# A change to a kernel

A Trainium2 kernel in Tile. Each change is traced through the code before it is run; then its result is given, and at the end why.

## The inputs

The reference program's inputs, by name, type and shape:

~~~text
x: float32 [3327, 64]
adj: float32 [3327, 3327]
L0_gnn_W1: float32 [64, 64]
L0_gnn_wih1: float32 [192, 64]
L0_gnn_whh1: float32 [192, 64]
L0_gnn_bih1: float32 [192]
L0_gnn_bhh1: float32 [192]
L0_gnn_W2: float32 [64, 64]
L0_gnn_wih2: float32 [192, 64]
L0_gnn_whh2: float32 [192, 64]
L0_gnn_bih2: float32 [192]
L0_gnn_bhh2: float32 [192]
L1_gnn_weight: float32 [64, 64]
L1_gnn_bias: float32 [64]
L2_gnn_W0: float32 [64, 64]
L2_gnn_b0: float32 [64]
L2_gnn_W1: float32 [64, 64]
L2_gnn_b1: float32 [64]
L2_gnn_W2: float32 [64, 64]
L2_gnn_b2: float32 [64]
L3_gnn_W: float32 [2, 128, 64]
~~~

## The kernel

This version passes the check below.

~~~python
from collections import deque
from contextlib import ExitStack
import concourse.bass as bass
import concourse.tile as tile
from concourse import mybir
from concourse.masks import make_identity
from concourse._compat import with_exitstack
F32 = mybir.dt.float32
BF16 = mybir.dt.bfloat16
I16 = mybir.dt.int16
AF = mybir.ActivationFunctionType
ALU = mybir.AluOpType
AX = mybir.AxisListType
N, D = 3327, 64
P = 128
NB = 13
NQ = 2 * NB
HALF = NB * P
NP = 2 * HALF
CH = [(0, 3), (3, 6), (6, 9), (9, 13), (3, 5), (5, 6)]
NC = 4
PARTS = (4, 5)
CWM = 512
GROUPS = [(0, 1), (2, 3)]
GWM = 7 * P
EPS = 1e-5
TWO7 = float(2 ** 7)
TWO27 = float(2 ** 27)
CAP = 100.0
BITS = (CAP - 128.0) * TWO7
W1, IH1, HH1, W2, IH2, HH2 = 0, 1, 4, 7, 8, 11
WL1, WL2, WL3 = 14, 15, 18
NW = 22
BI1, BH1, BI2, BH2, BL1 = 0, 3, 6, 9, 12
NBIAS = 13
PLAIN, RANKED, SQUARED = range(3)
KIND = [PLAIN, PLAIN, RANKED, SQUARED, SQUARED, SQUARED, PLAIN, PLAIN]
COUNT = -1
NBUF = 20
LOAD = 44
PREPARE = 6
MASK = 24
EXPAND = 3
RESERVE = 3
SPECIAL = None
STREAM_US = 0.86
def chunk_of(b):
    return next(c for c, (b0, b1) in enumerate(CH[:NC]) if b0 <= b < b1)
def sources_of(*chunks):
    return [s * NB + b for c in chunks for s in range(2) for b in range(*CH[c])]
def upper(n):
    return slice(n * D, (n + 1) * D)
@with_exitstack
def kernel_body(
    ctx: ExitStack,
    tc: tile.TileContext,
    x: bass.AP,
    adjT: bass.AP,
    weights: bass.AP,
    bias_cols: bass.AP,
    bias_rows: bass.AP,
    out: bass.AP,
):
    nc = tc.nc
    const = ctx.enter_context(tc.tile_pool(name="const", bufs=1))
    feat = ctx.enter_context(tc.tile_pool(name="feat", bufs=2))
    work = ctx.enter_context(tc.tile_pool(name="work", bufs=4))
    psum = ctx.enter_context(tc.tile_pool(name="psum", bufs=1, space=bass.MemoryType.PSUM))
    ET = mybir.EngineType
    ctx.enter_context(tc.manual_schedule(engines={ET.PE, ET.DVE, ET.Activation, ET.Pool, ET.SP}))
    xs = const.tile([P, NB, 2, D], F32, name="xs")
    for g0, g1 in (CH[0], (CH[0][1], NB)):
        nc.sync.dma_start(out=xs[:, g0:g1], in_=x[:, g0:g1])
    slots = [const.tile([P, 2, GWM], F32, name=f"adj{i}") for i in range(NBUF)]
    mhalf = const.tile([P, 8], F32, name="mhalf")
    nc.gpsimd.memset(mhalf, -0.5)
    bd = const.tile([P, 4, P], F32, name="bd")
    cells = const.tile([P, 2, 2, 4, D], F32, name="cells")
    stage = const.tile([P, 7 * D + NBIAS], F32, name="stage")
    w3 = const.tile([P, 2, 2, D], F32, name="w3")
    both = [const.tile([P, 2, (b1 - b0) * P], F32, name=f"both{c}") for c, (b0, b1) in enumerate(CH[:NC])]
    both += [both[1][:, :, (CH[c][0] - CH[1][0]) * P:(CH[c][1] - CH[1][0]) * P] for c in PARTS]
    bcol = const.tile([P, NBIAS], F32, name="bcol")
    brow = const.tile([P, 4, D], F32, name="brow")
    ident = const.tile([P, P], F32, name="ident")
    make_identity(nc, ident)
    tri = const.tile([P, P], BF16, name="tri")
    behind = const.tile([P, NQ - 1 + D], BF16, name="behind")
    bitsb = const.tile([P, 1], F32, name="bitsb")
    totals = [const.tile([P, sum(CH[c][1] - CH[c][0] for c in g) * P], BF16, name=f"totals{i}")
              for i, g in enumerate(GROUPS)]
    lastw = [const.tile([P, sum(CH[c][1] - CH[c][0] for c in g) * P], I16, name=f"lastw{i}")
             for i, g in enumerate(GROUPS)]
    lasty = const.tile([P, 2, 3, D], BF16, name="lasty")
    bsum = const.tile([P, 2, 2], F32, name="bsum")
    nc.gpsimd.memset(behind, 0.0)
    nc.gpsimd.memset(behind[:, 0:NQ], 1.0)
    nc.gpsimd.affine_select(out=behind[:, NQ - 1:NQ], in_=behind[:, NQ - 1:NQ], pattern=[[0, 1]],
                            compare_op=ALU.is_gt, fill=0.0, base=2 - P, channel_multiplier=1)
    def load_cell(cell):
        nc.sync.dma_start(out=stage[upper(0), :7 * D].rearrange("p (w f) -> p w f", f=D),
                          in_=weights[:, (W1, W2)[cell]:(W1, W2)[cell] + 7])
        if cell == 0:
            nc.sync.dma_start(out=stage[upper(0), 7 * D:], in_=bias_cols)
    def unfold_cell(cell):
        n = 3 * D + (NBIAS if cell == 0 else 0)
        i, ps = take()
        for h in range(2):
            nc.tensor.matmul(ps[upper(h), :n], ident[:, :D], stage[:, 4 * D:4 * D + n], start=True, stop=True)
        v = ps[:, :3 * D].rearrange("p (g f) -> p g f", f=D)
        for h in range(2):
            nc.vector.tensor_copy(cells[upper(1 - h), cell, h, 0:3], v[upper(1 - h)])
        if cell == 0:
            nc.vector.tensor_copy(bcol, ps[:, 3 * D:n])
        give(i)
    def fold_cell(cell):
        i, ps = take()
        for n in range(2):
            for h in range(2):
                nc.tensor.matmul(ps[upper(h), upper(n)], stage[:, :D], ident[:, :D], start=True, stop=True)
        tr = work.tile([P, P], F32, name="t2")
        nc.scalar.copy(tr, ps[:, :P])
        give(i)
        yield 1.0
        i, ps = take()
        mm(ps[:, :3 * D], tr, stage[:, D:4 * D])
        v = ps[:, :3 * D].rearrange("p (g f) -> p g f", f=D)
        for h in range(2):
            nc.vector.tensor_copy(cells[upper(h), cell, h, 0:2], v[upper(h), 0:2])
            nc.vector.tensor_copy(cells[upper(h), cell, h, 3], v[upper(h), 2])
        give(i)
    ahead = {}
    rooms = [None, None]
    def ahead_of_cell(c):
        finish(c)
        g = c // 2
        if rooms[g] is None:
            rooms[g] = Mask(sum(width(ch) for ch in GROUPS[g]))
        w0 = (CH[c][0] - CH[GROUPS[g][0]][0]) * P
        ahead[c] = rooms[g].view.rearrange("p s w -> p (s w)").bitcast(F32)[:, w0:w0 + width(c)]
        i, ps = take()
        for s in range(2):
            nc.tensor.matmul(ps[upper(1 - s), :width(c)], cells[:, 0, s, 2, :], both[c][:, s], start=True, stop=True)
        nc.scalar.copy(ahead[c], ps[:, :width(c)])
        give(i)
    def more_constants():
        nc.gpsimd.memset(stage, 0.0)
        nc.gpsimd.memset(cells, 0.0)
        for c in range(NC):
            for h in range(2):
                nc.gpsimd.memset(both[c][upper(h), h], 0.0)
        nc.gpsimd.memset(bd, 0.0)
        yield 5.0
        load_cell(0)
        yield 20.0
        unfold_cell(0)
        yield 1.0
        full = work.tile([P, P], BF16, name="t2")
        nc.gpsimd.memset(full, -TWO7)
        nc.gpsimd.affine_select(out=tri, in_=full, pattern=[[-1, P]], compare_op=ALU.is_gt, fill=0.0,
                                base=0, channel_multiplier=1)
        nc.gpsimd.affine_select(out=tri, in_=tri, pattern=[[-1, P]], compare_op=ALU.not_equal, fill=TWO7 * TWO7,
                                base=0, channel_multiplier=1)
        nc.gpsimd.memset(tri[:, P - 1:P], 0.0)
        nc.gpsimd.memset(bitsb, BITS)
        nc.gpsimd.memset(lasty, 0.0)
        wide = work.tile([P, P], F32, name="t2")
        nc.gpsimd.memset(wide, 0.0)
        for i, (bi, bh) in enumerate(((BI1, BH1), (BI2, BH2))):
            nc.vector.tensor_add(bsum[:, i], bcol[:, bi:bi + 2], bcol[:, bh:bh + 2])
        nc.vector.tensor_scalar(wide[0:D], wide[0:D], bcol[0:D, BL1:BL1 + 1], None, op0=ALU.add)
        yield 3.0
        i, ps = take()
        mm(ps[:, :D], wide, ident[:, :D])
        nc.vector.tensor_copy(brow[:, 3], ps[:, :D])
        give(i)
        yield 1.0
        yield from fold_cell(0)
        for c in range(NC):
            yield 1.0
            ahead_of_cell(c)
        yield 50.0
        load_cell(1)
        yield 20.0
        unfold_cell(1)
        yield from fold_cell(1)
        yield 30.0
        for h in range(2):
            nc.sync.dma_start(out=bd[upper(h), :, upper(h)], in_=weights[:, WL1:WL3])
            for i in range(2):
                nc.sync.dma_start(out=w3[upper(h), :, i], in_=weights[:, WL3 + (h + i) % 2:NW:2])
        yield 5.0
        nc.sync.dma_start(
            out=brow[:, 0:3],
            in_=bass.AP(tensor=bias_rows.tensor, offset=bias_rows.offset, ap=[[0, P], [D, 3], [1, D]]),
        )
    def blocks(c):
        return CH[c][1] - CH[c][0]
    def width(c):
        return blocks(c) * P
    def mm(out, lhsT, rhs, start=True, stop=True):
        for h in range(2):
            hs = slice(h * D, (h + 1) * D)
            nc.tensor.matmul(out[hs], lhsT[:, hs], rhs, start=start, stop=stop)
    idle_sums, idle_temps = deque(range(4)), deque(range(4, 8))
    banks = [psum.tile([P, CWM], F32, name=f"sum{i}") for i in range(4)]
    banks += [psum.tile([P, CWM], F32, name=f"temp{i}") for i in range(4)]
    released = [0] * 8
    def take(sums=False, either=True):
        either = either and not sums
        pool = idle_sums if sums else idle_temps
        if either and idle_sums and (not pool or released[idle_sums[0]] < released[pool[0]]):
            pool = idle_sums
        for c in list(tasks):
            if not pool and c not in running:
                advance(c)
        i = pool.popleft()
        return i, banks[i]
    def give(i):
        released[i] = max(released) + 1
        (idle_sums if i < 4 else idle_temps).append(i)
    def nodes(c):
        return feat.tile([P, blocks(c), 2, D], F32, name=f"y{c}")
    def flat(t):
        return t.rearrange("p b s d -> p b (s d)")
    def groups(t):
        return t.rearrange("p b s d -> p (b s) d")
    def xchunk(c):
        return xs[:, CH[c][0]:CH[c][1]]
    def view(ps, c):
        return ps[:, :width(c)].rearrange("p (b f) -> p b f", f=P)
    tasks = {}
    running = set()
    def advance(c):
        running.add(c)
        try:
            tasks[c][1] = next(tasks[c][0])
        except StopIteration:
            del tasks[c]
        running.discard(c)
    def begin(c, task):
        finish(c)
        tasks[c] = [task, 0.0]
        advance(c)
    def finish(c):
        while c in tasks:
            advance(c)
    def later_task(us, task):
        yield us
        yield from task
    def spend(us):
        for c in list(tasks):
            if c in tasks and c not in running:
                tasks[c][1] -= us
                if tasks[c][1] <= 0:
                    advance(c)
    y = [[None] * NC for _ in range(8)]
    after = [None] * 8
    sums = {}
    dead = deque(range(NBUF))
    class Tile:
        def __init__(self, q, g, in_place, early=False):
            self.q, self.g, self.in_place, self.early, self.uses = q, g, in_place, early, 0
            self.b0 = CH[GROUPS[g][0]][0]
            self.w = sum(width(c) for c in GROUPS[g])
            self.slot = self.mask = None
            self.squares = set()
        def cols(self, c):
            w0 = (CH[c][0] - self.b0) * P
            return slice(w0, w0 + width(c))
        def load(self):
            self.slot = dead.popleft()
            w0 = self.b0 * P
            nc.sync.dma_start(out=slots[self.slot][:, :, :self.w],
                              in_=adjT[self.q * P:(self.q + 1) * P, :].rearrange(
                                  "p (s w) -> p s w", s=2)[:, :, w0:w0 + self.w])
        def view(self, *c):
            return slots[self.slot][:, :, self.cols(*c) if c else slice(0, self.w)]
        def used(self):
            self.uses -= 1
            if self.uses == 0:
                dead.append(self.slot)
    spare = deque()
    class Mask:
        def __init__(self, w):
            if not spare:
                i = dead.popleft()
                spare.extend([(i, 0), (i, 1)])
            self.at = spare.popleft()
            i, h = self.at
            both = slots[i].bitcast(BF16).rearrange("p s w -> p (s w)")
            self.view = both[:, h * 2 * GWM:h * 2 * GWM + 2 * w].rearrange("p (s w) -> p s w", s=2)
        def free(self):
            i, h = self.at
            if (i, 1 - h) in spare:
                spare.remove((i, 1 - h))
                dead.append(i)
            else:
                spare.append(self.at)
    def square(sq, v, turn):
        if turn % 3 or any(ch in tasks or (2, ch) in sums for ch in range(NC)):
            nc.scalar.activation(sq, v, AF.Square)
        else:
            nc.vector.tensor_tensor(sq, v, v, ALU.mult)
    def prepare(k, c, t):
        if t is SPECIAL:
            return
        kind = KIND[k] if k != COUNT else COUNT
        if kind in (RANKED, COUNT) and t.mask is None:
            make_mask(t, kind)
        if kind == SQUARED and t.in_place and c not in t.squares:
            t.squares.add(c)
            square(t.view(c), t.view(c), t.q + c)
    pieces = deque()
    def make_mask(t, kind):
        t.mask = Mask(t.w)
        rows = P - 1 if kind == RANKED else P
        def piece(half):
            nc.vector.tensor_scalar(t.mask.view[:rows, half], t.view()[:rows, half], 0.0, None, op0=ALU.not_equal)
            if half == 0 and kind == RANKED:
                for ch in GROUPS[t.g]:
                    finish(("count", ch))
                nc.gpsimd.dma_start(out=t.mask.view[P - 1:P], in_=totals[t.g][t.q:t.q + D + 1:D, :])
            if half == 1:
                t.used()
        pieces.extend([(t, 0, piece), (t, 1, piece)])
    def mask_pieces(n=0, t=None):
        while pieces and (n > 0 or any(u is t for u, _, _ in pieces)):
            _, half, piece = pieces.popleft()
            piece(half)
            n -= 1
    def expand(k, c, t):
        if k == COUNT:
            return None
        w = width(c)
        if t is SPECIAL:
            g = c // 2
            w0 = (CH[c][0] - CH[GROUPS[g][0]][0]) * P
            finish(NC + 1 + g)
            return lastw[g][:, w0:w0 + w].bitcast(BF16)
        if KIND[k] == PLAIN or (KIND[k] == SQUARED and t.in_place):
            return t.view(c)
        if KIND[k] == SQUARED:
            room = Mask(t.w)
            wide = room.view.rearrange("p s w -> p (s w)").bitcast(F32)[:, :2 * w].rearrange("p (s w) -> p s w", s=2)
            square(wide, t.view(c), t.q + c)
            squared[k, c, t] = room
            return wide
        wide = work.tile([P, 2, CWM], I16, name="e", bufs=4)[:, :, :w]
        mask_pieces(t=t)
        for s in range(2):
            i, ps = take()
            mm(ps[:, :w], tri, t.mask.view[:, s, t.cols(c)])
            own = chunk_of(t.q % NB) in GROUPS[t.g]
            busy = any((k - 1, ch) in sums for ch in GROUPS[t.g])
            if t.g == 1 and not own and any(y[3][ch] is None for ch in GROUPS[0]):
                on_vector = s and c == GROUPS[1][1]
            else:
                on_vector = s and (own if t.g == 0 and (own or busy) else c == GROUPS[t.g][1] or t.g == 1 and not own)
            if on_vector:
                nc.vector.tensor_scalar(wide[:, s], ps[:, :w], BITS, 0.0, op0=ALU.add, op1=ALU.max)
            else:
                nc.scalar.activation(wide[:, s], ps[:, :w], AF.Relu, bias=bitsb)
            give(i)
        spend(STREAM_US * w / CWM * 0.5)
        if c == GROUPS[t.g][1]:
            t.mask.free()
        return wide.bitcast(BF16)
    counts = {}
    squared = {}
    def count(t, first, last):
        mask_pieces(t=t)
        for c in GROUPS[t.g]:
            w = width(c)
            if first:
                counts[c] = take(either=False)
            for s in range(2):
                nc.tensor.matmul(counts[c][1][s * D:(s + 1) * D, :w], behind[:, NQ - 1 - t.q:NQ - 1 - t.q + D],
                                 t.mask.view[:, s, t.cols(c)], start=first, stop=last)
            spend(STREAM_US * w / CWM * 0.25)
            if last:
                begin(("count", c), count_done(c))
        t.mask.free()
    def count_done(c):
        g = c // 2
        w = width(c)
        w0 = (CH[c][0] - CH[GROUPS[g][0]][0]) * P
        i, ps = counts.pop(c)
        yield 0.8
        nc.scalar.copy(totals[g][:, w0:w0 + w], ps[:, :w])
        give(i)
    def last_sources(g):
        w = sum(width(c) for c in GROUPS[g])
        w0 = CH[GROUPS[g][0]][0] * P
        room = Mask(w)
        v = room.view.rearrange("p s w -> p (s w)").bitcast(F32)
        nc.gpsimd.memset(v, 0.0)
        yield 4.0
        rows = adjT.rearrange("(q p) (s n) -> q p s n", p=P, s=2)
        for s in range(2):
            nc.sync.dma_start(out=v[s * D:s * D + NQ], in_=rows[:, P - 1, s, w0:w0 + w])
        yield 12.0
        nc.vector.tensor_scalar(v, v, 0.0, 129.0 * TWO7, op0=ALU.not_equal, op1=ALU.mult)
        for c in GROUPS[g]:
            finish(("count", c))
        yield 1.0
        nc.vector.scalar_tensor_tensor(v, totals[g], -TWO7, v, op0=ALU.mult, op1=ALU.add)
        yield 1.5
        nc.scalar.activation(lastw[g], v, AF.Relu, bias=bitsb)
        room.free()
    def propagate(k, c, t, rhs, first, last):
        if k == COUNT:
            count(t, first, last)
            return
        w = width(c)
        if first:
            sums[k, c] = [take(sums=True) for _ in range(2 if k == 7 and c == PARTS[1] else 1)]
            sums[k, c] = [sums[k, c][0], sums[k, c][-1]]
        acc = sums[k, c]
        if t is SPECIAL:
            for ch in range(NC):
                if ch != c:
                    finish(ch)
            terms = [[lasty[:, h, i, :] for h in range(2)] for i in range(3)]
            rhs = [rhs, rhs]
        else:
            s, b = divmod(t.q, NB)
            cs = chunk_of(b)
            if y[k][cs] is None:
                finish(cs)
            terms = [[yk[:, b - CH[cs][0], s, :]] * 2 for yk in (y[k][cs] if KIND[k] == RANKED else [y[k][cs]])]
            rhs = [rhs[:, h, :] for h in range(2)]
            if KIND[k] != RANKED:
                t.used()
            if (k, c, t) in squared:
                squared.pop((k, c, t)).free()
        for n, yq in enumerate(terms):
            for h in range(2):
                nc.tensor.matmul(acc[h][1][h * D:(h + 1) * D, :w], yq[h], rhs[h], start=first and n == 0,
                                 stop=last and n == len(terms) - 1)
        if t is not SPECIAL and t.early and t.mask is None:
            make_mask(t, RANKED)
        spend(STREAM_US * w / CWM * (0.75 if KIND[k] == RANKED else 1.0))
        if last:
            begin(c, after[k](c, sums.pop((k, c))))
    units = []
    def put(k, c, t):
        units.append((k, c, t))
        if k == COUNT or KIND[k] != RANKED or c == GROUPS[t.g][0]:
            t.uses += 1
    class Counting:
        def __init__(self, g, lag):
            self.g, self.lag, self.waiting = g, lag, deque()
        def add(self, t):
            self.waiting.append(t)
            if len(self.waiting) > self.lag:
                self.next()
        def next(self):
            put(COUNT, self.g, self.waiting.popleft())
        def rest(self):
            while self.waiting:
                self.next()
    def alone(g, k, sweep, lag=None, parts=False):
        tiles = [Tile(q, g, KIND[k] == SQUARED) for q in sources_of(*range(NC))]
        counting = Counting(g, lag)
        chunks = (GROUPS[g][0], *PARTS) if parts else GROUPS[g]
        for t in tiles[:NQ - sweep]:
            for c in chunks:
                put(k, c, t)
            if lag is not None:
                counting.add(t)
        for c in chunks:
            for t in tiles[NQ - sweep:]:
                put(k, c, t)
                if lag is not None and c == GROUPS[g][0]:
                    counting.add(t)
        counting.rest()
    def joint(g, k, sweep, later, keep, lag=None):
        a, b = GROUPS[g]
        in_place = KIND[k] != PLAIN and KIND[k + 1] == SQUARED
        early = (KIND[k], KIND[k + 1]) == (PLAIN, RANKED)
        waiting = deque()
        counting = Counting(g, lag)
        def both(t):
            for c in (a, b):
                put(k, c, t)
            if lag is not None:
                counting.add(t)
        def second(n):
            for _ in range(n):
                if waiting:
                    t = waiting.popleft()
                    for c in (a, b):
                        put(k + 1, c, t)
        for q in sources_of(*GROUPS[1 - g]):
            t = Tile(q, g, in_place, early)
            both(t)
            waiting.append(t)
            if len(waiting) > later:
                second(1)
        own = [[Tile(q, g, in_place, early) for q in sources_of(c)] for c in (a, b)]
        all_own = own[0] + own[1]
        for n, t in enumerate(all_own[:-sweep]):
            both(t)
            second(len(waiting) + n + 1 > later if early else min(2, len(waiting) - keep))
        counting.rest()
        for c in (a, b):
            for t in all_own[-sweep:]:
                put(k, c, t)
                if lag is not None and c == a:
                    counting.add(t)
            if KIND[k] == RANKED:
                units.append((k, c, SPECIAL))
        counting.rest()
        second(len(waiting))
        for t in own[0]:
            for c in (a, b):
                put(k + 1, c, t)
        for c in (a, b):
            for t in own[1]:
                put(k + 1, c, t)
            if KIND[k + 1] == RANKED:
                units.append((k + 1, c, SPECIAL))
    def is_masked(k, c, t):
        return k != COUNT and KIND[k] == RANKED and t is not SPECIAL and not t.early and t.mask is None
    def run():
        total = {}
        for k, c, t in units:
            total[k, c] = total.get((k, c), 0) + 1
        done = {}
        loaded, masked, prepared, expanded = 0, 0, 0, deque()
        for i, (k, c, t) in enumerate(units):
            while loaded < len(units) and loaded < i + LOAD:
                u = units[loaded][2]
                if u is not SPECIAL and u.slot is None:
                    if len(dead) <= RESERVE and loaded > i + EXPAND:
                        break
                    u.load()
                loaded += 1
            while masked < min(loaded, i + MASK):
                if is_masked(*units[masked]):
                    if not spare and len(dead) <= RESERVE + 1:
                        break
                    make_mask(units[masked][2], RANKED)
                masked += 1
            while prepared < min(loaded, i + PREPARE):
                prepare(*units[prepared])
                prepared += 1
            while len(expanded) < min(EXPAND + 1, len(units) - i):
                assert prepared > i + len(expanded)
                expanded.append(expand(*units[i + len(expanded)]))
            if k != 2:
                mask_pieces(1 + len(pieces) // 6)
            elif not (c in GROUPS[0] and (t is SPECIAL or chunk_of(t.q % NB) in GROUPS[0])):
                mask_pieces(1)
            elif i % 3 == 0 and all(y[2][ch] is not None for ch in GROUPS[0]):
                mask_pieces(1)
            n = done[k, c] = done.get((k, c), 0) + 1
            propagate(k, c, t, expanded.popleft(), n == 1, n == total[k, c])
    def evacuate(acc, c, busy=False):
        m = work.tile([P, CWM], F32, name="t2")[:, :width(c)]
        if c % 2 or busy:
            nc.scalar.copy(m, acc[0][1][:, :width(c)])
        else:
            nc.vector.tensor_copy(m, acc[0][1][:, :width(c)])
        give(acc[0][0])
        return m
    def dense_to_nodes(ft, w, c):
        i, ps = take()
        v = view(ps, c)
        for b in range(blocks(c)):
            mm(v[:, b, :], ft[:, b * P:(b + 1) * P], bd[:, w - WL1, :])
        return i, v
    def stacked_to_nodes(c, w):
        i, ps = take()
        v = view(ps, c)
        for b in range(blocks(c)):
            for s in range(2):
                for n in range(2):
                    nc.tensor.matmul(v[upper(n), b, upper(s)], both[c][:, s, b * P + n * D:b * P + (n + 1) * D], w(s),
                                     start=True, stop=True)
        return i, v
    def transpose_to_nodes(ft, c):
        i, ps = take()
        v = view(ps, c)
        for b in range(blocks(c)):
            for s in range(2):
                mm(v[:, b, upper(s)], ft[:, b * P:(b + 1) * P], ident[:, upper(1 - s)])
        return i, v
    def transpose_to_features(h, c):
        i, ps = take()
        for b in range(blocks(c)):
            for s in range(2):
                nc.tensor.matmul(ps[upper(1 - s), b * P:(b + 1) * P], h[:, b, s, :], ident, start=True, stop=True)
        for s in range(2):
            nc.scalar.copy(both[c][upper(1 - s), s], ps[upper(1 - s), :width(c)])
        give(i)
    def transpose_on_vector(h, c):
        for s in range(2):
            to = both[c][:, s].rearrange("p (b q n) -> p b q n", q=4, n=32)
            for q in range(4):
                for f in range(2):
                    at = (1 - s) * D + f * 32
                    nc.vector.transpose(to[at:at + 32, :, q], h[q * 32:(q + 1) * 32, :, s, f * 32:(f + 1) * 32])
                if q % 2:
                    yield 1.5
    def evacuate_stacked(acc, c):
        nc.scalar.copy(both[c][upper(0), 0], acc[0][1][upper(0), :width(c)])
        nc.vector.tensor_copy(both[c][upper(1), 1], acc[1][1][upper(1), :width(c)])
        for i in {acc[0][0], acc[1][0]}:
            give(i)
    def layernorm_relu(h, c, scale=None, pace=1.0, squares_on_scalar=False):
        n = 2 * blocks(c)
        v = groups(xchunk(c))
        st = work.tile([P, 4, 8], F32, name="st", bufs=4)
        xc = work.tile([P, 8, D], F32, name="t2")
        nc.vector.tensor_reduce(st[:, 0, :n], v, AX.X, ALU.add)
        nc.vector.tensor_scalar(st[:, 1, :n], st[:, 0, :n], 1.0 / D, None, op0=ALU.mult)
        nc.vector.tensor_tensor(xc[:, :n], v, st[:, 1, :n, None].to_broadcast([P, n, D]), ALU.subtract)
        yield 1.5 * pace
        if squares_on_scalar:
            nc.scalar.activation(groups(h), xc[:, :n], AF.Square)
        else:
            nc.vector.tensor_tensor(groups(h), xc[:, :n], xc[:, :n], ALU.mult)
        nc.vector.tensor_reduce(st[:, 2, :n], groups(h), AX.X, ALU.add)
        nc.vector.tensor_scalar(st[:, 2, :n], st[:, 2, :n], 1.0 / D, EPS, op0=ALU.mult, op1=ALU.add)
        yield 1.5 * pace
        nc.gpsimd.tensor_tensor(st[:, 3, :n], st[:, 2, :n], mhalf[:, :n], ALU.pow)
        yield 1.5 * pace
        if scale is not None:
            nc.vector.tensor_scalar(st[:, 3, :n], st[:, 3, :n], scale, None, op0=ALU.mult)
        nc.vector.scalar_tensor_tensor(groups(h), xc[:, :n], 0.0, st[:, 3, :n, None].to_broadcast([P, n, D]),
                                       op0=ALU.max, op1=ALU.mult)
    def residual(v, c, relu=False):
        if relu:
            nc.vector.scalar_tensor_tensor(flat(xchunk(c)), v[1], 0.0, flat(xchunk(c)), op0=ALU.max, op1=ALU.add)
        else:
            nc.vector.tensor_tensor(flat(xchunk(c)), flat(xchunk(c)), v[1], ALU.add)
        give(v[0])
    def add_row(c, i):
        n = 2 * blocks(c)
        nc.vector.tensor_tensor(groups(xchunk(c)), groups(xchunk(c)),
                                brow[:, i:i + 1, :].to_broadcast([P, n, D]), ALU.add)
    def gru(acc, c, bi, bh, cell, pace=1.0):
        w = width(c)
        evacuate_stacked(acc, c)
        yield 0.8 * pace
        at = dead.popleft()
        r, z, d = (slots[at].rearrange("p s w -> p (s w)")[:, i * CWM:i * CWM + w] for i in range(3))
        def gate(g):
            i, ps = take()
            for s in range(2):
                nc.tensor.matmul(ps[upper(1 - s), :w], cells[:, cell, s, g, :], both[c][:, s], start=True, stop=True)
            return i, ps
        for g, v in enumerate((r, z)):
            i, ps = gate(g)
            nc.scalar.activation(v, ps[:, :w], AF.Sigmoid, bias=bsum[:, cell, g:g + 1])
            give(i)
        nh = None if cell == 0 else gate(2)
        ni = gate(3)
        yield 1.0 * pace
        nc.vector.scalar_tensor_tensor(r, ahead[c] if nh is None else nh[1][:, :w], bcol[:, bh + 2:bh + 3], r,
                                       op0=ALU.add, op1=ALU.mult)
        nc.vector.tensor_tensor(r, r, ni[1][:, :w], ALU.add)
        give(ni[0])
        if nh is not None:
            give(nh[0])
        else:
            del ahead[c]
            if not any(ch in ahead for ch in GROUPS[c // 2]):
                rooms[c // 2].free()
        yield 1.0 * pace
        nc.scalar.activation(r, r, AF.Tanh, bias=bcol[:, bi + 2:bi + 3])
        yield 0.8 * pace
        for s in range(2):
            u = upper(1 - s)
            nc.vector.tensor_tensor(d[u], both[c][u, s], r[u], ALU.subtract)
        nc.vector.tensor_tensor(d, d, z, ALU.mult)
        nc.vector.tensor_tensor(d, d, r, ALU.add)
        if cell == 0:
            nc.vector.tensor_scalar(both[c][upper(0), 1], d[upper(0)], 0.0, None, op0=ALU.max)
        yield 2.4 * pace
        if cell == 0:
            nc.scalar.activation(both[c][upper(1), 0], d[upper(1)], AF.Relu)
            yield 1.0 * pace
        return at, d
    def in_three(h, c):
        room = both[c].bitcast(BF16).rearrange("p s w -> p (s w)")[:, :blocks(c) * 2 * 3 * D]
        room = room.rearrange("p (b s i d) -> p b s i d", s=2, i=3, d=D)
        terms = [room[:, :, :, i, :] for i in range(3)]
        for i in range(2):
            yield 0.8
            nc.scalar.copy(terms[i], h)
            yield 0.8
            nc.vector.tensor_tensor(terms[2] if i else h, h, terms[i], ALU.subtract)
        yield 1.5
        b0, b1 = CH[c]
        for s in range(2):
            for k in range(2):
                q = k * D + s * NB
                nc.gpsimd.dma_start(out=lasty[q + b0:q + b1, k], in_=room[P - 1:P, :, s])
        return terms
    def before_0(c):
        h = nodes(c)
        yield from layernorm_relu(h, c)
        y[0][c] = h
        yield 12.0 + 3.0 * c
        transpose_to_features(h, c)
    def after_0(c, acc):
        at, _ = yield from gru(acc, c, BI1, BH1, 0)
        dead.append(at)
        i, v = stacked_to_nodes(c, lambda s: ident[:, upper(1 - s)])
        yield 0.8
        yk = nodes(c)
        nc.vector.tensor_copy(flat(yk), v)
        give(i)
        y[1][c] = yk
    def after_1(c, acc):
        pace = 1.0 if c in GROUPS[0] else 1.2
        at, h2T = yield from gru(acc, c, BI2, BH2, 1, pace)
        v = transpose_to_nodes(h2T, c)
        dead.append(at)
        yield 0.8 * pace
        residual(v, c, relu=True)
        yk = nodes(c)
        yield from layernorm_relu(yk, c, TWO27, 1.2 * pace, squares_on_scalar=c in GROUPS[1])
        y[2][c] = yield from in_three(yk, c)
        yield 80.0 if c in GROUPS[1] else 14.0
        add_row(c, 3)
    def after_2(c, acc):
        m = evacuate(acc, c)
        yield 1.4
        v = dense_to_nodes(m, WL1, c)
        yield 1.2
        residual(v, c)
        yk = nodes(c)
        yield from layernorm_relu(yk, c, squares_on_scalar=c in GROUPS[0])
        y[3][c] = yk
        yield 15.0
        add_row(c, 2)
    def after_hop(k):
        def done(c, acc):
            m = evacuate(acc, c)
            yield 0.8
            v = dense_to_nodes(m, WL2 + k - 3, c)
            yield 0.8
            yk = nodes(c)
            n = 2 * blocks(c)
            nc.vector.tensor_tensor(groups(yk), v[1].rearrange("p b (s d) -> p (b s) d", d=D),
                                    brow[:, k - 3:k - 2, :].to_broadcast([P, n, D]), ALU.add)
            give(v[0])
            y[k + 1][c] = yk
        return done
    def after_5(c, acc):
        m = evacuate(acc, c)
        yield 0.8
        v = dense_to_nodes(m, WL2 + 2, c)
        yield 0.8
        residual(v, c)
        yk = nodes(c)
        yield from layernorm_relu(yk, c)
        y[6][c] = yk
        yield 8.0
        yield from transpose_on_vector(yk, c)
    def after_6(c, acc):
        evacuate_stacked(acc, c)
        yield 0.8
        v = stacked_to_nodes(c, lambda s: w3[:, 0, s])
        yk = nodes(c)
        nc.scalar.activation(flat(yk), v[1], AF.Tanh)
        give(v[0])
        y[7][c] = yk
        yield 8.0
        yield from transpose_on_vector(yk, c)
    def after_7(c, acc):
        evacuate_stacked(acc, c)
        yield 0.8
        v = stacked_to_nodes(c, lambda s: w3[:, 1, s])
        t = work.tile([P, 4, 2, D], F32, name="t2")[:, :blocks(c)]
        nc.scalar.activation(flat(t), v[1], AF.Tanh)
        give(v[0])
        yield 0.8
        nc.vector.tensor_tensor(flat(xchunk(c)), flat(xchunk(c)), flat(t), ALU.add)
        g0, g1 = CH[c]
        nc.scalar.dma_start(out=out[:, g0:g1], in_=xs[:, g0:g1])
    after[:] = [after_0, after_1, after_2, after_hop(3), after_hop(4), after_5, after_6, after_7]
    alone(0, 0, sweep=2, lag=5)
    joint(1, 0, sweep=6, later=4, keep=3, lag=2)
    joint(0, 1, sweep=4, later=20, keep=0)
    joint(1, 2, sweep=6, later=5, keep=1)
    joint(0, 3, sweep=8, later=4, keep=4)
    joint(1, 4, sweep=8, later=4, keep=4)
    joint(0, 5, sweep=8, later=4, keep=4)
    joint(1, 6, sweep=8, later=4, keep=4)
    alone(0, 7, sweep=6, parts=True)
    for c in (0, 0, 1, 0, 1, 2, 1, 2, 3, 2, 3, 3):
        if c in tasks:
            advance(c)
        else:
            begin(c, before_0(c))
    begin(NC, more_constants())
    begin(NC + 1, later_task(70.0, last_sources(0)))
    begin(NC + 2, later_task(140.0, last_sources(1)))
    run()
    for c in list(tasks):
        finish(c)
def kernel(**inputs):
    import numpy as np
    import concourse.bacc as bacc
    from concourse.bass_utils import run_bass_kernel_spmd
    a = {k: np.asarray(v) for k, v in inputs.items()}
    xp = np.zeros((NP, D), a["x"].dtype)
    xp[:N] = a["x"]
    adjT = np.zeros((NP, NP), a["adj"].dtype)
    adjT[:N, :N] = a["adj"].T
    def gates(w):
        return [w[g * D:(g + 1) * D].T for g in range(3)]
    mats = [a["L0_gnn_W1"], *gates(a["L0_gnn_wih1"]), *gates(a["L0_gnn_whh1"]),
            a["L0_gnn_W2"], *gates(a["L0_gnn_wih2"]), *gates(a["L0_gnn_whh2"]),
            a["L1_gnn_weight"], a["L2_gnn_W0"].T, a["L2_gnn_W1"].T, a["L2_gnn_W2"].T,
            a["L3_gnn_W"][0, :D], a["L3_gnn_W"][0, D:], a["L3_gnn_W"][1, :D], a["L3_gnn_W"][1, D:]]
    cols = [a["L0_gnn_bih1"].reshape(3, D), a["L0_gnn_bhh1"].reshape(3, D),
            a["L0_gnn_bih2"].reshape(3, D), a["L0_gnn_bhh2"].reshape(3, D), a["L1_gnn_bias"][None]]
    arrays = {
        "in_x": np.ascontiguousarray(xp.reshape(2, NB, P, D).transpose(2, 1, 0, 3)),
        "in_adjT": adjT,
        "in_weights": np.ascontiguousarray(np.stack(mats, axis=1)),
        "in_bias_cols": np.ascontiguousarray(np.concatenate(cols, axis=0).T),
        "in_bias_rows": np.stack([a["L2_gnn_b0"], a["L2_gnn_b1"], a["L2_gnn_b2"]]),
    }
    nc = bacc.Bacc("TRN2", target_bir_lowering=False, num_devices=1)
    args = [nc.dram_tensor(k, v.shape, mybir.dt.from_np(v.dtype), kind="ExternalInput").ap()
            for k, v in arrays.items()]
    args.append(nc.dram_tensor("out_0", (P, NB, 2, D), F32, kind="ExternalOutput").ap())
    with tile.TileContext(nc) as tc:
        kernel_body(tc, *args)
    r = run_bass_kernel_spmd(nc, [arrays], core_ids=[0])
    got = r.results[0]["out_0"]
    return np.ascontiguousarray(got.transpose(2, 1, 0, 3).reshape(NP, D)[:N])
~~~

## The check

Each version is built for the chip and then run in the instruction-level simulator with its race detector on. The run must end, and the outputs must be finite and agree with the reference within bounds. A version can fail by a data race, a semaphore race, a deadlock, NaN or inf, wrong values, a read of memory that it has not written, or a refusal by the build. The simulator fills memory that was never written with NaN and refuses most reads of bytes that still belong to an earlier tile. Tile gives a tile its slot at its first write; tiles of one tag take their slots in the order in which the code first writes them, while other ready work may be reordered; a deadlock over slots is found when the kernel is built.

## Change 1, to the kernel above

~~~diff
--- before.py
+++ after.py
@@ -350,7 +350,9 @@
         mask_pieces(t=t)
         for s in range(2):
             i, ps = take()
-            mm(ps[:, :w], tri, t.mask.view[:, s, t.cols(c)])
+            for h in range(2):
+                for r in range(2):
+                    nc.tensor.matmul(ps[upper(h), :w], tri[upper(r), upper(h)], t.mask.view[upper(r), s, t.cols(c)], start=r == 0, stop=r == 1)
             own = chunk_of(t.q % NB) in GROUPS[t.g]
             busy = any((k - 1, ch) in sums for ch in GROUPS[t.g])
             if t.g == 1 and not own and any(y[3][ch] is None for ch in GROUPS[0]):
~~~

### Trace

1. The diff has one hunk, in `expand`, on the RANKED path. It replaces `mm(ps[:, :w], tri, t.mask.view[:, s, t.cols(c)])` with four matmuls over `h` and `r`. Each takes 64 rows of `tri` and of the mask half and writes 64 partitions of the bank that `take()` returned. It adds no tile, tag, DMA or semaphore call. The unit list and the `take`/`give` order are unchanged.

2. Operand shapes. The old helper issued two matmuls, `lhsT[:, hs]` being [128, 64] against a [128, w] mask, with output [64, w]. The new ones are `tri[upper(r), upper(h)]`, [64, 64], against `t.mask.view[upper(r), s, cols]`, [64, w]. Both operands start at partition 0 for r=0 and 64 for r=1, and the output starts at 0 or 64. Width is 384 for chunks 0 to 2 and 512 for chunk 3, so at most 2048 bytes, one bank. Both operands stay bf16 and the sum stays fp32. Starts at 0 and 64 are permitted tile positions. Legality closes here.

3. Are all bytes read already written? `tri` gets its full 128 by 128 from two `affine_select` calls and a memset of the last column. The mask's rows 0 to 126 come from `piece`, and row 127 from `nc.gpsimd.dma_start(out=t.mask.view[P - 1:P], ...)`. `mask_pieces(t=t)` still runs before the loop. The r=1 matmul reads rows 64 to 127, including the DMA row, under the same tile. No new byte is read, so this closes.

4. Do the accumulation flags give the right sum? Trip h=0, r=0 has start=True: bits cleared over the bank for quadrants 0 and 1, then overwrite. Trip h=0, r=1 has start=False, stop=True: it adds. Trip h=1, r=0 clears quadrants 2 and 3 only, since the zero region is bank by written quadrants. Trip h=1, r=1 adds. The h=0 result survives. In exact order the sum is over the same 128 rows.

5. Would the split sum differ numerically? `tri` holds 0, -128 or 16384 and the mask holds 0 or 1 plus a bf16 count in row 127. Multiples of 128 of this size are exact in fp32, so regrouping into two halves changes nothing. Values close, provided both writes land.

6. Do both writes land? The row tile comes from where the operands start in SBUF. For h=0, r=0 uses array rows 0 to 63 and r=1 uses rows 64 to 127, both in column tile 0, both into partitions 0 to 63 of the same bank. The trip h=1 repeats this on partitions 64 to 127. The Trainium skill's page on the PSUM buffer says that different row tiles may not access one PSUM bank at the same time and that software must synchronise them; two such writes into one bank and quadrant raised a collision error, or gave silently wrong sums at 1 to 2 columns. Here w is at least 384, well above the four columns where the error was measured.

7. Does anything order r=0 before r=1? Both are on the tensor queue, back to back, with no other instruction between them. The TensorE page of the skill says that matmuls in distinct row groups run concurrently, starting about 4 ns apart. In-order start and completion do not keep a 384-column stream from overlapping its neighbour. The diff adds no wait, and the automatic dependency between two tensor-engine instructions is queue order only, which does not suffice across row tiles. `manual_schedule` is set for PE, and no printed line adds a semaphore between the pair. The suspicion is followed to a failure.

8. Could the h boundary also collide? The last matmul for h=0 uses rows 64 to 127 and partitions 0 to 63; the next uses rows 0 to 63 and partitions 64 to 127. This is again a pair of different row tiles in one bank, in different quadrants. It is weaker than the pair of step 7, and that pair is enough.

9. Is this pattern used elsewhere? `propagate`, `gate`, `stacked_to_nodes` and `unfold_cell` all contract over the full 128 partitions, with `both`, `cells` and `stage` zero-padded for that. Their paired matmuls differ in column tile only. So the changed line is the only place with two row tiles in a bank.

10. Other faults. `give(i)` still follows the ScalarE or VectorE read, so release order and slot counts are unchanged, and no new wait can form a cycle. The build has no shape to object to. The first fault to be met is the unordered pair of row-tile writes to one PSUM bank, at the first RANKED unit, on every schedule. The forecast is a PSUM bank conflict reported as a data race.

Verdict before the run: it fails with a data race (chance of passing: 9 in 100).

### Result

The version failed with a data race.

~~~text
PsumBankConflict: PSUM bank conflict (core 0): PE WRITE(temp3_128) and the earlier PE WRITE(temp3_128) both use PSUM bank 7, partitions 0-31, and nothing orders them: the earlier instruction is PE instruction #980 and engine PE is only synchronized with PE instructions through #904. PSUM collision: two Tensor Engine matmuls from different row tiles (stationary operands at SBUF partitions 0 and 64, tiling mode 64x64) write the same PSUM bank quadrant (partitions 0-63 and 0-63) without ordering. The PE array runs different row tiles of one tiling mode concurrently; on trn2 this is NRT error 1004 (PSUM_COLLISION) at 4 or more fp32 columns per matmul and silently wrong sums at 1-2 columns.
Prior Instruction I-1384 :  PE Matmult out=[dt.float32@temp3_128_set:[[512, 64], [1, 384]]] in=[dt.bfloat16@adj12_84_set:[[3584, 64], [1, 384]], dt.bfloat16@tri_109_set:[[128, 64], [1, 64]]] start_tensor_calc=True stop_tensor_calc=False tile_size=(64, 64) tile_position=(0, 0) ldweights=False 
Current Instruction I-1385 :  PE Matmult wait:S[DMASW0_49]>=16 out=[dt.float32@temp3_128_set:[[512, 64], [1, 384]]] in=[dt.bfloat16@adj12_84_set+229376:[[3584, 64], [1, 384]], dt.bfloat16@tri_109_set+8192:[[128, 64], [1, 64]]] start_tensor_calc=False stop_tensor_calc=True tile_size=(64, 64) tile_position=(64, 0) ldweights=False 
~~~

## Trying a fix

Steps 6 and 7 found this: instruction #980, I-1384, is `h=0, r=0` at tile position (0, 0); I-1385 is `r=1` at (64, 0), both in `temp3`, bank 7. PE is synchronized only through #904; the repair must supply a wait between the row tiles.

~~~diff
--- before.py
+++ after.py
@@ -351,6 +351,8 @@
         for s in range(2):
             i, ps = take()
-            for h in range(2):
-                for r in range(2):
+            for r in range(2):
+                if r == 1:
+                    nc.vector.tensor_copy(tri[:, D - 1:D + 1], tri[:, D - 1:D + 1])
+                for h in range(2):
                     nc.tensor.matmul(ps[upper(h), :w], tri[upper(r), upper(h)], t.mask.view[upper(r), s, t.cols(c)], start=r == 0, stop=r == 1)
             own = chunk_of(t.q % NB) in GROUPS[t.g]
~~~

The copy rewrites columns 63 and 64 of `tri` unchanged. It must wait for both `r=0` readers, and both `r=1` readers must wait for it, so PE gains the missing order. No bank or SBUF byte is added. The two open groups occupy different quadrants, as in `propagate`. The main risk is a wait elided or a cycle through the vector queue; program order makes both unlikely. Chance of passing: 84 in 100.

The patched version passed the check.

The run confirms that the in-place copy of `tri` orders the two row tiles; the patched version was not run on a chip. It cures the fault and keeps all four matmuls. The loop swap lets one copy serve both halves; by itself it would leave each same-quadrant pair to queue order. Both `r=0` matmuls now end before either `r=1` matmul starts, so the copy also orders `h=1, r=0` before `h=0, r=1`, a pair in different quadrants that the message does not name. "must supply a wait" is too strong: a bank per row tile, summed afterwards, would also do.

## Why change 1 failed

The deciding rule is in the message and the Trainium skill's PSUM page: different row tiles of one tiling mode run concurrently, and software has to order their writes to one bank quadrant. Queue order does not. Before the change, `mm` contracted all 128 rows in one matmul per half, so no second row tile existed. A chip would be harmed: the page measured error 1004 at 4 or more columns.

The trace in hindsight. The forecast was right, and steps 6 and 7 decided it: operand starts 0 and 64, one bank, the same partitions, and only queue order between the writes. Step 7's "The diff adds no wait" is true of the source; the built I-1385 does carry a wait, but on a DMA semaphore, which does not order the two matmuls. The result settles that `manual_schedule` brought no ordering for this pair. Step 8's doubt about row tiles in different quadrants stays open: the message names the same-quadrant pair, and the patched version orders that step's pair of row tiles too.

To carry over. When two matmuls of one tiling mode take operands from different row tiles, as the pieces of a split contraction do, check whether they write the same PSUM bank and quadrant, accumulating or not: start/stop flags and queue order do not order different row tiles; a wait or an explicit drain between them, or a bank each, cures it.
